# A change to a kernel

A Trainium2 kernel in raw Bass. Each change is traced through the code before it is run; then its result is given, and at the end why.

## The inputs

The reference program's inputs, by name, type and shape:

~~~text
dense_ctx: float32 [512, 16]
ids: int32 [512, 39]
tbl_0: float32 [1000, 16]
tbl_1: float32 [12500, 16]
tbl_2: float32 [1000, 16]
tbl_3: float32 [12500, 16]
tbl_4: float32 [12500, 16]
tbl_5: float32 [12500, 16]
tbl_6: float32 [125000, 16]
tbl_7: float32 [1250, 16]
tbl_8: float32 [125000, 16]
tbl_9: float32 [12500, 16]
tbl_10: float32 [1250, 16]
tbl_11: float32 [12500, 16]
tbl_12: float32 [125000, 16]
tbl_13: float32 [12500, 16]
tbl_14: float32 [1000, 16]
tbl_15: float32 [125000, 16]
tbl_16: float32 [125000, 16]
tbl_17: float32 [1000, 16]
tbl_18: float32 [1250, 16]
tbl_19: float32 [1250, 16]
tbl_20: float32 [125000, 16]
tbl_21: float32 [1000, 16]
tbl_22: float32 [125000, 16]
tbl_23: float32 [12500, 16]
tbl_24: float32 [125000, 16]
tbl_25: float32 [12500, 16]
tbl_26: float32 [1250, 16]
tbl_27: float32 [12500, 16]
tbl_28: float32 [12500, 16]
tbl_29: float32 [1000, 16]
tbl_30: float32 [1000, 16]
tbl_31: float32 [12500, 16]
tbl_32: float32 [125000, 16]
tbl_33: float32 [1000, 16]
tbl_34: float32 [1000, 16]
tbl_35: float32 [12500, 16]
tbl_36: float32 [1250, 16]
tbl_37: float32 [12500, 16]
tbl_38: float32 [125000, 16]
W_top1: float32 [272, 512]
b_top1: float32 [512]
W_top2: float32 [512, 256]
b_top2: float32 [256]
W_top3: float32 [256, 1]
L0_rec_W0: float32 [1521, 128]
L0_rec_W1: float32 [4992, 128]
~~~

## The kernel

This version passes the check below.

~~~python
from contextlib import ExitStack
import concourse.bass as bass
from concourse import mybir
F32 = mybir.dt.float32
F32R = mybir.dt.float32r
BF16 = mybir.dt.bfloat16
I32 = mybir.dt.int32
ALU = mybir.AluOpType
ACT = mybir.ActivationFunctionType
P = 128
B, NF, D, O = 512, 39, 16, 128
CTX, H1, H2 = 16, 512, 256
TILE = 128
TILES = B // TILE
PAIRS = NF * (NF + 1) // 2
KT = -(-PAIRS // P)
REM = PAIRS - (KT - 1) * P
LEAP = 32
R = 3 * NF
COLS = 512
GROUPS = TILE * D // COLS
GB = COLS // D
BB = P // D
SUB = GB // BB
MX = NF + 1
SELS = KT + 1
GS = TILES * GROUPS
M1, M2 = H1 // P, H2 // P
STEP = KT
BACK = STEP - 1
ROWS0 = 2 * NF
TURNED = R + BACK
WIN = BACK + NF + 2 * STEP
EARLY = 32
CHUNKS = 4
NR = 9
NL = 2
NE = 2
CH = GS * CHUNKS
SMALL = 1000
LOOK_T = 2
LOOK_S = 8
LOOK_P = SMALL // LOOK_S
PARTS = 3
def tiles_of(i):
    return (0,) if i == 0 else (2 * i - 1, 2 * i)
def right_index(c):
    return c // CHUNKS * (CHUNKS - 1) + max(c % CHUNKS - 1, 0)
def right_chunk(rc):
    return rc // (CHUNKS - 1) * CHUNKS + 1 + rc % (CHUNKS - 1)
def turns_first(q):
    return q % GROUPS == GROUPS - 1 and q < GS - 1
L2_SHARE = 6
def layer2_part(c):
    t, i = c // (GROUPS * CHUNKS) - 1, c % (GROUPS * CHUNKS) - (CHUNKS + 1)
    if t < 0 or t == TILES - 1 or i < 0:
        return None
    m0 = i * L2_SHARE
    return (t, m0, min(m0 + L2_SHARE, NF)) if m0 < NF else None
def mlp_tile(q):
    return q // GROUPS - 1 if q % GROUPS == GROUPS - 1 and q >= GROUPS else None
def turn_entries():
    tile = [[("tile", t, b) for b in range(4)] for t in range(TILES)]
    e = [[("e", q, 0)] for q in range(GS)]
    z = [[("z", q, j) for j in range(SUB)] for q in range(GS)]
    out = tile[0]
    for q in range(GS):
        out = out + (tile[q // GROUPS + 1] if turns_first(q) else []) + (z[q - 1] if q else []) + e[q]
    return out + z[GS - 1]
def field(m):
    return (m - BACK) % NF
def cin_tower(nc, A, out):
    ctx = ExitStack()
    with ctx:
        def sb(name, shape, dt=F32):
            return ctx.enter_context(nc.sbuf_tensor(name, shape, dt))
        def sem(name):
            return ctx.enter_context(nc.semaphore(name))
        def windows(ap, offset, *dims):
            return bass.AP(ap.tensor, ap.offset + offset, [ap.ap[0]] + [list(d) for d in dims])
        look = [f for f in range(NF) if A[f"tbl_{f}"].shape[0] == SMALL]
        NL1 = len(look)
        look_banks = [look[n:n + 4] for n in range(0, NL1, 4)]
        def gathered(t, f0, f1):
            return sum(1 for f in range(f0, f1) if t >= LOOK_T or f not in look)
        ident = sb("ident", [P, P])
        sel = sb("sel", [NF, SELS, P], BF16)
        pick = sb("pick", [NF, WIN], BF16)
        own = sb("own", [P, BB])
        shift = sb("shift", [NF, R])
        onehot = sb("onehot", [P, SELS, WIN], BF16)
        wr = sb("wr", [R, KT, O])
        w1 = sb("w1", [P, NF, O])
        wt1 = sb("wt1", [P, 2, H1])
        wt1_ctx = sb("wt1_ctx", [CTX, H1])
        wt2 = sb("wt2", [P, M1, H2])
        wt3 = sb("wt3", [P, M2])
        b1 = sb("b1", [P, M1])
        b2 = sb("b2", [P, M2])
        ctx_t = sb("ctx_t", [CTX, B])
        ids = sb("ids", [P, TILES, NF], I32)
        emb = sb("emb", [P, NE, NF * D])
        ext = sb("ext", [P, D, TURNED])
        turned_room = [sb(f"turned{p}", [P, GROUPS, COLS]) for p in range(2)]
        turned = [there[0:TURNED, :, :] for there in turned_room]
        left = [sb(f"left{p}", [R, COLS]) for p in range(NL)]
        prod0 = [sb(f"prod0{p}", [ROWS0, COLS]) for p in range(2)]
        right_all = sb("right", [P, NR * 2, COLS])
        right = [right_all[:, 2 * p:2 * p + 2, :] for p in range(NR)]
        x1_sb = [sb(f"x1_sb{p}", [P, SUB, O]) for p in range(2)]
        diag = [sb(f"diag{p}", [P, SUB, BB, MX]) for p in range(2)]
        z_all = sb("z_sb", [P, 2, MX, TILE])
        z_sb = [z_all[:, p] for p in range(2)]
        look_first = sb("look_first", [LOOK_P, 1], I32)
        look_first_f = sb("look_first_f", [LOOK_P, 1])
        ids_f = sb("ids_f", [P, LOOK_T, NF])
        z_room = [z_all[0:LOOK_P, p, :, :].rearrange("p m b -> p (m b)") for p in range(2)]
        look_tbl = z_room[1][:, 0:NL1 * LOOK_S * D].rearrange("p (n s d) -> p n s d", s=LOOK_S, d=D)
        look_ids = [there.rearrange("p (n b) -> p n b", b=TILE) for there in (
            z_room[1][:, NL1 * LOOK_S * D:NL1 * (LOOK_S * D + TILE)],
            turned_room[1][:, :, :].rearrange("p g c -> p (g c)")[0:LOOK_P, 0:NL1 * TILE])]
        look_parts = z_room[1][:, NL1 * (LOOK_S * D + TILE):NL1 * (LOOK_S * D + TILE) + NL1 * LOOK_S * PARTS * D // 2].bitcast(
            BF16).rearrange("p (n s a d) -> p n s a d", s=LOOK_S, a=PARTS, d=D)
        r2_sb = sb("r2_sb", [P, TILE])
        h1_sb = sb("h1_sb", [P, M1, TILE])
        h2_sb = sb("h2_sb", [P, M2, TILE])
        y_sb = sb("y_sb", [1, B])
        from_ctx = sb("from_ctx", [P, M1, B])
        h1_sum = sb("h1_sum", [P, M1, TILE])
        warm = sb("warm", [1, 1])
        spare = right_all[:, :, :].rearrange("p a b -> p (a b)")
        w0 = spare[:, 0:KT * O]
        w0_mirror = spare[:, KT * O:2 * KT * O]
        look_hot = z_room[0][:, 0:LOOK_S * NL1 * TILE // 2].bitcast(BF16).rearrange("p (s n b) -> p s n b", s=LOOK_S, b=TILE)
        w0_parts = sb("w0_parts", [P, KT, 2, O], F32R)
        place_all = sb("place", [P, 3, STEP * R], F32R)
        place = [place_all[:, p, :] for p in range(3)]
        bank = [ctx.enter_context(nc.psum_tensor(f"bank{n}", [P, 512], F32)) for n in range(8)]
        ps_x = bank[0:2]
        ps_turn = bank[2:5]
        ps_mlp = bank[5]
        ps_left = bank[6:8]
        ps_place = [bank[n][0:R, :].rearrange("r (k h o) -> r k h o", k=2, o=O) for n in range(4)]
        ps_look_ids = bank[4:7]
        ps_look = bank[4:6]
        ps_onehot = bank[7]
        ps_last1 = [bank[n][:, 0:TILE] for n in (6, 7, 0, 1)]
        ps_last2 = bank[2:2 + M2]
        ps_last_y = bank[4]
        turn_order = turn_entries()
        def turn_bank(*entry):
            return ps_turn[turn_order.index(entry) % 3]
        def x_bank(q):
            return ps_x[q % 2]
        s_ids = sem("s_ids")
        s_look_tbl = sem("s_look_tbl")
        s_look_first = sem("s_look_first")
        s_ids_f = sem("s_ids_f")
        s_look_ids = sem("s_look_ids")
        s_look_part = sem("s_look_part")
        s_look_rest = sem("s_look_rest")
        s_look_ids_sb = sem("s_look_ids_sb")
        s_look_hot = sem("s_look_hot")
        s_look = sem("s_look")
        s_look_emb = sem("s_look_emb")
        s_sel = sem("s_sel")
        s_ident = sem("s_ident")
        s_w0 = sem("s_w0")
        s_w1 = sem("s_w1")
        s_ctx_in = sem("s_ctx_in")
        s_wt = sem("s_wt")
        s_ps_onehot = sem("s_ps_onehot")
        s_onehot = sem("s_onehot")
        s_w0_sum = sem("s_w0_sum")
        s_w0_hi = sem("s_w0_hi")
        s_w0_lo = sem("s_w0_lo")
        s_twice = sem("s_twice")
        s_place = sem("s_place")
        s_placed = sem("s_placed")
        s_wr_a = sem("s_wr_a")
        s_wr_d = sem("s_wr_d")
        s_own = sem("s_own")
        s_ones = sem("s_ones")
        s_gather_early = [sem(f"s_gather_early{t}") for t in range(TILES)]
        s_gather = [sem(f"s_gather{t}") for t in range(TILES)]
        s_ext = sem("s_ext")
        s_turn = sem("s_turn")
        s_turned_a = sem("s_turned_a")
        s_turned_d = sem("s_turned_d")
        s_left_in = [sem(f"s_left_in{p}") for p in range(NL)]
        s_right_in = [sem(f"s_right_in{p}") for p in range(NR)]
        s_left_ps = sem("s_left_ps")
        s_shift = sem("s_shift")
        s_left_first = sem("s_left_first")
        s_prod = sem("s_prod")
        s_l1 = sem("s_l1")
        s_x1 = sem("s_x1")
        s_m = sem("s_m")
        s_diag = sem("s_diag")
        s_z = sem("s_z")
        s_z_sb = sem("s_z_sb")
        s_r2 = sem("s_r2")
        s_r2_sb = sem("s_r2_sb")
        s_ctx = sem("s_ctx")
        s_from_ctx = sem("s_from_ctx")
        s_h1_sum = sem("s_h1_sum")
        s_h1 = sem("s_h1")
        s_h1_sb = sem("s_h1_sb")
        s_h2 = sem("s_h2")
        s_h2_sb = sem("s_h2_sb")
        s_y = sem("s_y")
        s_y_sb = sem("s_y_sb")
        s_out = sem("s_out")
        block = ctx.enter_context(nc.Block())
        @block.sync
        def _(sp):
            sp.dma_start(ids[:, :, :], A["ids"].rearrange("(t p) f -> p t f", p=P)).then_inc(s_ids, 16)
            sp.dma_start(ident[:, :], A["ident"]).then_inc(s_ident, 16)
            sp.dma_start(sel[:, :, :], A["sel"][0:NF, :, :].bitcast(BF16)).then_inc(s_sel, 16)
            for j0, j1, f0 in ((0, BACK, NF - BACK), (BACK, BACK + NF, 0), (BACK + NF, WIN, 0)):
                sp.dma_start(pick[:, j0:j1], A["sel_m"][0:NF, f0:f0 + j1 - j0].bitcast(BF16)).then_inc(s_sel, 16)
            sp.dma_start(w0, A["w0"].rearrange("p k o -> p (k o)")).then_inc(s_w0, 16)
            sp.dma_start(w0_mirror, A["w0_mirror"].rearrange("p k o -> p (k o)")).then_inc(s_w0, 16)
            for n, f in enumerate(look):
                sp.dma_start(look_tbl[:, n, :, :], A[f"tbl_{f}"].rearrange("(p s) d -> p s d", s=LOOK_S)).then_inc(s_look_tbl, 16)
            sp.dma_start(wt1_ctx[:, :], A["wt1_ctx"]).then_inc(s_ctx_in, 16)
            sp.dma_start(ctx_t[:, :], A["ctx_t"]).then_inc(s_ctx_in, 16)
            sp.dma_start(b1[:, :], A["b1"]).then_inc(s_ctx_in, 16)
            sp.dma_start(w1[:, :, :], A["w1"]).then_inc(s_w1, 16)
            sp.dma_start(wt1[:, :, :], A["wt1"]).then_inc(s_wt, 16)
            sp.dma_start(wt2[:, :, :], A["wt2"]).then_inc(s_wt, 16)
            sp.dma_start(wt3[:, :], A["wt3"]).then_inc(s_wt, 16)
            sp.dma_start(b2[:, :], A["b2"]).then_inc(s_wt, 16)
            def load_left(q):
                t, g = divmod(q, GROUPS)
                if q > NL:
                    sp.wait_ge(s_left_ps, q - NL)
                for i in range(3):
                    sp.dma_start(left[q % NL][i * NF:(i + 1) * NF, :],
                                 turned[t % 2][BACK + STEP * i:BACK + STEP * i + NF, g, :],
                                 ).then_inc(s_left_in[q % NL], 16)
            def load_right(c):
                q, i = divmod(c, CHUNKS)
                t, g = divmod(q, GROUPS)
                rc = right_index(c)
                if rc >= NR:
                    sp.wait_ge(s_l1, right_chunk(rc - NR) + 1)
                for n, k in enumerate(tiles_of(i)):
                    sp.dma_start(right[rc % NR][0:R, n, :], turned[t % 2][k:k + R, g, :]).then_inc(s_right_in[rc % NR], 16)
            for q in range(GS):
                if q % GROUPS == 0:
                    sp.wait_ge(s_turned_a, 2 * (q // GROUPS + 1))
                    sp.wait_ge(s_turned_d, 2 * (q // GROUPS + 1))
                if q > 0:
                    load_left(q)
                for i in range(1, CHUNKS):
                    load_right(q * CHUNKS + i)
            sp.wait_ge(s_y_sb, TILES)
            sp.dma_start(out.rearrange("b o -> o b"), y_sb[:, :]).then_inc(s_out, 16)
            sp.wait_ge(s_out, 16)
        @block.gpsimd
        def _(pool):
            nc.gpsimd.iota(look_first[:, :], pattern=[[0, 1]], base=0, channel_multiplier=LOOK_S).then_inc(s_look_first, 1)
            pool.wait_ge(s_ids, 16)
            for t in range(TILES):
                if t >= NE:
                    pool.wait_ge(s_ext, 3 * (t - NE + 1))
                for f in range(NF):
                    if gathered(t, f, f + 1) == 0:
                        continue
                    nc.gpsimd.indirect_dma_start(
                        out=emb[:, t % NE, f * D:(f + 1) * D], out_offset=None, in_=A[f"tbl_{f}"],
                        in_offset=bass.IndirectOffsetOnAxis(ap=ids[:, t, f:f + 1], axis=0),
                    ).then_inc(s_gather_early[t] if f < EARLY else s_gather[t], 16)
        def take_turned(copy, t, b):
            return copy(turned[t % 2][:, :, :].rearrange("r g (j d b) -> r d (g j) b", d=D, b=BB)[:, b * 4:(b + 1) * 4, :, :],
                        turn_bank("tile", t, b)[0:TURNED, :].rearrange("r (d n b) -> r d n b", d=4, b=BB))
        @block.scalar
        def _(act):
            def extend(t, f0, f1):
                fields = emb[:, t % NE, :].rearrange("p (f d) -> p d f", d=D)
                thrice = ext[:, :, BACK:TURNED].rearrange("p d (i f) -> p i d f", i=3)
                nc.scalar.copy(thrice[:, :, :, f0:f1], fields[:, :, f0:f1].unsqueeze(1).to_broadcast([P, 3, D, f1 - f0]),
                               ).then_inc(s_ext, 1)
            def extend_early(t):
                if t:
                    act.wait_ge(s_turn, 4 * t)
                if t < LOOK_T:
                    act.wait_ge(s_look_emb, (t + 1) * NL1)
                act.wait_ge(s_gather_early[t], 16 * gathered(t, 0, EARLY))
                extend(t, 0, EARLY)
            def extend_late(t):
                act.wait_ge(s_gather[t], 16 * gathered(t, EARLY, NF))
                extend(t, EARLY, NF)
                nc.scalar.copy(ext[:, :, 0:BACK], emb[:, t % NE, :].rearrange("p (f d) -> p d f", d=D)[:, :, NF - BACK:NF],
                               ).then_inc(s_ext, 1)
            def take_turned_a(t):
                for b in (0, 2):
                    act.wait_ge(s_turn, 4 * t + b + 1)
                    take_turned(nc.scalar.copy, t, b).then_inc(s_turned_a, 1)
            def take_left(q):
                act.wait_ge(s_left_in[q % NL], 48 * ((q + 1) // NL))
                if q >= 2:
                    act.wait_ge(s_prod, (q - 1) * CHUNKS)
                nc.scalar.copy(ps_left[q % 2][0:R, :], left[q % NL][0:R, :]).then_inc(s_left_ps, 1)
            def take_x1(q):
                act.wait_ge(s_l1, (q + 1) * CHUNKS)
                nc.scalar.copy(x1_sb[q % 2][:, :, :],
                               x_bank(q)[:, :].rearrange("p (j o) -> p j o", j=SUB)).then_inc(s_x1, 1)
            def take_z(q, j):
                act.wait_ge(s_z, q * SUB + j + 1)
                t, g = divmod(q, GROUPS)
                b0 = g * GB + j * BB
                nc.scalar.copy(z_sb[t % 2][:, :, b0:b0 + BB].rearrange("n m b -> n b m"),
                               turn_bank("z", q, j)[:, 0:BB * MX].rearrange("n (b m) -> n b m", m=MX)).then_inc(s_z_sb, 1)
            def take_r2(t):
                act.wait_ge(s_r2, t + 1)
                nc.scalar.copy(r2_sb[:, :], ps_mlp[:, 0:TILE]).then_inc(s_r2_sb, 1)
            def take_h1(t):
                act.wait_ge(s_h1_sum, t + 1)
                nc.scalar.activation(h1_sb[:, :, :], h1_sum[:, :, :], ACT.Relu).then_inc(s_h1_sb, 1)
            def take_h2(t):
                act.wait_ge(s_h2, t + 1)
                for m in range(M2):
                    last = nc.scalar.activation(h2_sb[:, m, :], ps_mlp[:, m * TILE:(m + 1) * TILE], ACT.Relu,
                                                bias=b2[:, m:m + 1])
                last.then_inc(s_h2_sb, 1)
            def take_y(t):
                act.wait_ge(s_y, t + 1)
                nc.scalar.copy(y_sb[:, t * TILE:(t + 1) * TILE], ps_mlp[0:1, 0:TILE]).then_inc(s_y_sb, 1)
            act.wait_ge(s_ids, 16)
            nc.scalar.copy(warm[:, :], ids[0:1, 0, 0:1])
            for t in range(LOOK_T):
                act.wait_ge(s_look_ids, (t + 1) * NL1)
                for n, fields in enumerate(look_banks):
                    nc.scalar.copy(look_ids[t][:, 4 * n:4 * n + len(fields), :],
                                   ps_look_ids[n][0:LOOK_P, 0:len(fields) * TILE].rearrange("p (n b) -> p n b", b=TILE),
                                   ).then_inc(s_look_ids_sb, 1)
            act.wait_ge(s_look_tbl, 16 * NL1)
            for i in range(PARTS):
                if i:
                    act.wait_ge(s_look_rest, i)
                nc.scalar.copy(look_parts[:, :, :, i, :], look_tbl[:, :, :, :]).then_inc(s_look_part, 1)
            act.wait_ge(s_w0_sum, 1)
            nc.scalar.copy(w0_parts[:, :, 0, :], w0.rearrange("p (k o) -> p k o", o=O)).then_inc(s_w0_hi, 1)
            act.wait_ge(s_ctx_in, 16 * 3)
            for m in range(M1):
                act.wait_ge(s_ctx, m + 1)
                nc.scalar.activation(from_ctx[:, m, :], bank[m][:, :], ACT.Identity,
                                     bias=b1[:, m:m + 1]).then_inc(s_from_ctx, 1)
            act.wait_ge(s_ident, 16)
            for i in range(3):
                there, off = shift[:, i * NF:(i + 1) * NF], BACK + STEP * i
                nc.scalar.copy(there[:, 0:NF - off], ident[0:NF, off:NF])
                nc.scalar.copy(there[:, NF - off:NF], ident[0:NF, 0:off]).then_inc(s_shift, 1)
            extend_early(0)
            act.wait_ge(s_placed, 2 * KT)
            for n, ps in enumerate(ps_place):
                k0, k1 = 2 * n, min(2 * n + 2, KT)
                nc.scalar.copy(wr[:, k0:k1, :], ps[:, 0:k1 - k0, 0, :]).then_inc(s_wr_a, 1)
            extend_late(0)
            take_turned_a(0)
            act.wait_ge(s_wt, 16 * 4)
            for q in range(GS):
                for i in range(CHUNKS):
                    c = q * CHUNKS + i
                    before = layer2_part(c - 1) if c else None
                    if before and before[2] == NF:
                        take_r2(before[0])
                    if i == 0 and turns_first(q):
                        extend_late(q // GROUPS + 1)
                    if q > 0 and i == 0:
                        take_x1(q - 1)
                    if i == 0 and turns_first(q):
                        take_turned_a(q // GROUPS + 1)
                    if q > 0 and mlp_tile(q - 1) is not None and i == 0:
                        take_h2(mlp_tile(q - 1))
                    if i == 1 and q < GS - 1:
                        take_left(q + 1)
                    if q > 0 and 1 <= i < 3:
                        take_z(q - 1, 2 * i - 2)
                        take_z(q - 1, 2 * i - 1)
                    if q > 0 and mlp_tile(q - 1) is not None and i == 2:
                        take_y(mlp_tile(q - 1))
                    if mlp_tile(q) is not None and i == 2:
                        take_h1(mlp_tile(q))
                    if i == CHUNKS - 1 and turns_first(q + 1):
                        extend_early((q + 1) // GROUPS + 1)
            take_x1(GS - 1)
            take_h2(TILES - 2)
            take_y(TILES - 2)
            for j in range(SUB):
                take_z(GS - 1, j)
            take_r2(TILES - 1)
            for m in range(M1):
                act.wait_ge(s_h1, TILES - 1 + m + 1)
                nc.scalar.activation(h1_sb[:, m, :], ps_last1[m], ACT.Relu, bias=b1[:, m:m + 1]).then_inc(s_h1_sb, 1)
            for m in range(M2):
                act.wait_ge(s_h2, TILES - 1 + m + 1)
                nc.scalar.activation(h2_sb[:, m, :], ps_last2[m][:, 0:TILE], ACT.Relu,
                                     bias=b2[:, m:m + 1]).then_inc(s_h2_sb, 1)
            act.wait_ge(s_y, TILES)
            nc.scalar.copy(y_sb[:, B - TILE:B], ps_last_y[0:1, 0:TILE]).then_inc(s_y_sb, 1)
        @block.vector
        def _(dve):
            def take_turned_d(t):
                for b in (1, 3):
                    dve.wait_ge(s_turn, 4 * t + b + 1)
                    take_turned(nc.vector.tensor_copy, t, b).then_inc(s_turned_d, 1)
            def multiply(c):
                if c >= CH:
                    return
                q, i = divmod(c, CHUNKS)
                t, g = divmod(q, GROUPS)
                if i == 0:
                    if q:
                        dve.wait_ge(s_left_ps, q)
                    else:
                        dve.wait_ge(s_left_first, 1)
                    if q >= 2:
                        dve.wait_ge(s_l1, (q - 2) * CHUNKS + 1)
                    nc.vector.tensor_tensor(prod0[q % 2][:, :], turned[t % 2][0:ROWS0, g, :], ps_left[q % 2][0:ROWS0, :],
                                            ALU.mult).then_inc(s_prod, 1)
                    return
                rc = right_index(c)
                dve.wait_ge(s_right_in[rc % NR], 32 * (rc // NR + 1))
                nc.vector.tensor_tensor(right[rc % NR][0:R], right[rc % NR][0:R],
                                        ps_left[q % 2][0:R, :].unsqueeze(1).to_broadcast([R, 2, COLS]),
                                        ALU.mult).then_inc(s_prod, 1)
            def spread(q, j):
                if j == 0:
                    dve.wait_ge(s_m, q + 1)
                if q >= 2:
                    dve.wait_ge(s_z, (q - 2) * SUB + j + 1)
                e_m = turn_bank("e", q, 0)[:, j * NF:(j + 1) * NF].unsqueeze(1)
                nc.vector.tensor_tensor(diag[q % 2][:, j, :, 0:NF], e_m.to_broadcast([P, BB, NF]),
                                        own[:, :].unsqueeze(2).to_broadcast([P, BB, NF]),
                                        ALU.mult).then_inc(s_diag, 1)
            def add_ctx(t):
                dve.wait_ge(s_h1, t + 1)
                nc.vector.tensor_tensor(h1_sum[:, :, :], ps_mlp[:, :].rearrange("p (m b) -> p m b", m=M1),
                                        from_ctx[:, :, t * TILE:(t + 1) * TILE], ALU.add).then_inc(s_h1_sum, 1)
            def meet(k2):
                r = P if k2 < KT - 1 else REM
                for n, (a, b) in enumerate(((0, k2 + 1), (k2 + 1, 0))):
                    e = 2 * k2 + n
                    if e >= 3:
                        dve.wait_ge(s_placed, e - 2)
                    to = place[e % 3][0:r, :]
                    last = nc.vector.tensor_tensor(to.rearrange("p (k i m) -> p k i m", k=STEP, i=3),
                                                   windows(onehot[0:r, a, :], BACK, (0, STEP), (STEP, 3), (1, NF)),
                                                   windows(ps_onehot[0:r, b * WIN:(b + 1) * WIN], 0,
                                                           (1, STEP), (0, 3), (1, NF)), ALU.mult)
                    if n:
                        last.then_inc(s_twice, 1)
                        dve.wait_ge(s_twice, k2 + 1)
                        last = nc.vector.tensor_tensor(to[:, BACK * R:BACK * R + NF], to[:, BACK * R:BACK * R + NF].bitcast(F32),
                                                       to[:, BACK * R:BACK * R + NF].bitcast(F32), ALU.subtract)
                    last.then_inc(s_place, 1)
            def compare(t, n):
                nc.vector.tensor_scalar(look_hot[:, n, :, :], look_ids[t][:, :, :], float(n), look_first_f[:, :],
                                        ALU.subtract, ALU.is_equal).then_inc(s_look_hot, 1)
            def take_look(t):
                dve.wait_ge(s_look, t + 1)
                for n, f in enumerate(look):
                    nc.vector.tensor_reduce(emb[:, t, f * D:(f + 1) * D],
                                            ps_look[t][:, n * PARTS * D:(n + 1) * PARTS * D].rearrange("b (a d) -> b d a", d=D),
                                            mybir.AxisListType.X, ALU.add).then_inc(s_look_emb, 1)
            dve.wait_ge(s_ids, 16)
            nc.vector.tensor_copy(ids_f[:, :, :], ids[:, 0:LOOK_T, :]).then_inc(s_ids_f, 1)
            dve.wait_ge(s_look_first, 1)
            nc.vector.tensor_copy(look_first_f[:, :], look_first[:, :]).then_inc(s_ids_f, 1)
            dve.wait_ge(s_ident, 16)
            nc.vector.tensor_reduce(own[:, :], ident[:, :].rearrange("p (d c) -> p c d", c=BB), mybir.AxisListType.X,
                                    ALU.add).then_inc(s_own, 1)
            dve.wait_ge(s_own, 1)
            for p in range(2):
                nc.vector.tensor_copy(diag[p][:, :, :, NF:MX],
                                      own[:, :].unsqueeze(1).unsqueeze(3).to_broadcast([P, SUB, BB, 1]),
                                      ).then_inc(s_ones, 1)
            dve.wait_ge(s_ps_onehot, 1)
            nc.vector.tensor_copy(onehot[:, :, :], ps_onehot[:, 0:SELS * WIN].rearrange("p (k f) -> p k f", f=WIN),
                                  ).then_inc(s_onehot, 1)
            dve.wait_ge(s_look_ids_sb, len(look_banks))
            dve.wait_ge(s_ids_f, 2)
            for n in range(LOOK_S):
                compare(0, n)
            for i in range(PARTS - 1):
                dve.wait_ge(s_look_part, i + 1)
                if i == 0:
                    dve.wait_ge(s_look_tbl, 16 * NL1)
                nc.vector.tensor_tensor(look_tbl[:, :, :, :], look_tbl[:, :, :, :], look_parts[:, :, :, i, :],
                                        ALU.subtract).then_inc(s_look_rest, 1)
            dve.wait_ge(s_w0, 16 * 2)
            nc.vector.tensor_tensor(w0, w0, w0_mirror, ALU.add).then_inc(s_w0_sum, 1)
            dve.wait_ge(s_onehot, 1)
            meet(0)
            dve.wait_ge(s_w0_hi, 1)
            dve.wait_ge(s_w0_sum, 1)
            nc.vector.tensor_tensor(w0_parts[:, :, 1, :], w0.rearrange("p (k o) -> p k o", o=O),
                                    w0_parts[:, :, 0, :].bitcast(F32), ALU.subtract).then_inc(s_w0_lo, 1)
            for k2 in range(1, KT):
                meet(k2)
                if k2 == 2:
                    take_look(0)
            dve.wait_ge(s_placed, 2 * KT)
            for n, ps in enumerate(ps_place):
                k0, k1 = 2 * n, min(2 * n + 2, KT)
                dve.wait_ge(s_wr_a, n + 1)
                nc.vector.tensor_tensor(wr[:, k0:k1, :], wr[:, k0:k1, :], ps[:, 0:k1 - k0, 1, :], ALU.add).then_inc(s_wr_d, 1)
            dve.wait_ge(s_look_ids_sb, 2 * len(look_banks))
            for n in range(LOOK_S // 2):
                compare(1, n)
            take_turned_d(0)
            dve.wait_ge(s_from_ctx, M1)
            for c in range(3):
                multiply(c)
            for q in range(GS):
                for i in range(CHUNKS):
                    c = q * CHUNKS + i
                    if q > 0 and i == 0:
                        for j in range(SUB):
                            spread(q - 1, j)
                    if i == 0 and turns_first(q):
                        take_turned_d(q // GROUPS + 1)
                    if i == 2 and mlp_tile(q) is not None:
                        add_ctx(mlp_tile(q))
                    multiply(c + 3)
                    if q == 0:
                        compare(1, LOOK_S // 2 + i)
                    if q == 1 and i == 3:
                        take_look(1)
            for j in range(SUB):
                spread(GS - 1, j)
        @block.tensor
        def _(pe):
            def take_turn(*entry):
                e = turn_order.index(entry)
                if e >= 3:
                    kind, n, j = turn_order[e - 3]
                    if kind == "tile":
                        pe.wait_ge(s_turned_d if j % 2 else s_turned_a, 2 * n + j // 2 + 1)
                    elif kind == "e":
                        pe.wait_ge(s_diag, (n + 1) * SUB)
                    else:
                        pe.wait_ge(s_z_sb, n * SUB + j + 1)
                return turn_bank(*entry)
            def turn_tile(t):
                for b in range(4):
                    ps = take_turn("tile", t, b)
                    if b == 0:
                        pe.wait_ge(s_ext, 3 * (t + 1))
                    for d in range(4):
                        last = nc.tensor.transpose(ps[0:TURNED, d * TILE:(d + 1) * TILE], ext[:, b * 4 + d, :], ident[:, :])
                    last.then_inc(s_turn, 1)
            def layer1(c):
                q, i = divmod(c, CHUNKS)
                x = x_bank(q)
                r = R if i else ROWS0
                if i == 0 and q >= 2:
                    pe.wait_ge(s_x1, q - 1)
                pe.wait_ge(s_prod, c + 1)
                for n, k in enumerate(tiles_of(i)):
                    prod = right[right_index(c) % NR][0:r, n, :] if i else prod0[q % 2][:, :]
                    for j in range(SUB):
                        last = nc.tensor.matmul(x[:, j * O:(j + 1) * O], prod[:, j * P:(j + 1) * P], wr[0:r, k, :],
                                                start=(k == 0 and j == 0), stop=(k == KT - 1 and j == SUB - 1))
                last.then_inc(s_l1, 1)
            def turn_e(q):
                t, g = divmod(q, GROUPS)
                ps = take_turn("e", q, 0)
                for j in range(SUB):
                    last = nc.tensor.transpose(ps[:, j * NF:(j + 1) * NF], turned[t % 2][0:NF, g, j * P:(j + 1) * P],
                                               ident[0:NF, 0:NF])
                last.then_inc(s_m, 1)
            def interact(q, j):
                if j == 0:
                    pe.wait_ge(s_x1, q + 1)
                pe.wait_ge(s_diag, q * SUB + j + 1)
                nc.tensor.matmul(take_turn("z", q, j)[:, 0:BB * MX], x1_sb[q % 2][:, j, :],
                                 diag[q % 2][:, j, :, :].rearrange("p b m -> p (b m)"),
                                 start=True, stop=True).then_inc(s_z, 1)
            def layer2(t, m0, m1):
                if m0 == 0:
                    pe.wait_ge(s_z_sb, (t + 1) * (GROUPS * SUB))
                    if t:
                        pe.wait_ge(s_y_sb, t)
                for m in range(m0, m1):
                    last = nc.tensor.matmul(ps_mlp[:, 0:TILE], w1[:, field(m), :], z_sb[t % 2][:, m, :],
                                            start=(m == 0), stop=(m == NF - 1))
                if m1 == NF:
                    last.then_inc(s_r2, 1)
            def hidden1(t):
                pe.wait_ge(s_r2_sb, t + 1)
                for m in range(M1):
                    o, w = ps_mlp[:, m * TILE:(m + 1) * TILE], slice(m * P, (m + 1) * P)
                    nc.tensor.matmul(o, wt1[:, 0, w], z_sb[t % 2][:, NF, :], start=True, stop=False)
                    last = nc.tensor.matmul(o, wt1[:, 1, w], r2_sb[:, :], start=False, stop=True)
                last.then_inc(s_h1, 1)
            def hidden2(t):
                pe.wait_ge(s_h1_sb, t + 1)
                for m in range(M2):
                    for c in range(M1):
                        last = nc.tensor.matmul(ps_mlp[:, m * TILE:(m + 1) * TILE], wt2[:, c, m * P:(m + 1) * P],
                                                h1_sb[:, c, :], start=(c == 0), stop=(c == M1 - 1))
                last.then_inc(s_h2, 1)
            def output(t):
                pe.wait_ge(s_h2_sb, t + 1)
                for c in range(M2):
                    last = nc.tensor.matmul(ps_mlp[0:1, 0:TILE], wt3[:, c:c + 1], h2_sb[:, c, :],
                                            start=(c == 0), stop=(c == M2 - 1))
                last.then_inc(s_y, 1)
            def broadcast_ids(t):
                for n, f in enumerate(look):
                    nc.tensor.matmul(ps_look_ids[n // 4][0:LOOK_P, n % 4 * TILE:(n % 4 + 1) * TILE],
                                     ids_f[:, t, f:f + 1].to_broadcast([P, LOOK_P]), ident[:, :],
                                     start=True, stop=True).then_inc(s_look_ids, 1)
            def look_up(t):
                for i in range(LOOK_S):
                    pe.wait_ge(s_look_hot, t * LOOK_S + i + 1)
                    for n in range(NL1):
                        last = nc.tensor.matmul(ps_look[t][:, n * PARTS * D:(n + 1) * PARTS * D], look_hot[:, i, n, :],
                                                look_parts[:, n, i, :, :].rearrange("p a d -> p (a d)"),
                                                start=(i == 0 and n == 0), stop=(i == LOOK_S - 1 and n == NL1 - 1))
                last.then_inc(s_look, 1)
            pe.wait_ge(s_ident, 16)
            pe.wait_ge(s_ids_f, 2)
            broadcast_ids(0)
            pe.wait_ge(s_sel, 16 * 4)
            for k in range(SELS):
                last = nc.tensor.matmul(ps_onehot[:, k * WIN:(k + 1) * WIN], sel[:, k, :], pick[:, :],
                                        start=True, stop=True)
            last.then_inc(s_ps_onehot, 1)
            pe.wait_ge(s_look_ids_sb, len(look_banks))
            broadcast_ids(1)
            pe.wait_ge(s_ctx_in, 16 * 3)
            for m in range(M1):
                nc.tensor.matmul(bank[m][:, :], wt1_ctx[:, m * P:(m + 1) * P], ctx_t[:, :],
                                 start=True, stop=True).then_inc(s_ctx, 1)
            pe.wait_ge(s_look_ids_sb, 2 * len(look_banks))
            pe.wait_ge(s_look_part, PARTS)
            look_up(0)
            pe.wait_ge(s_from_ctx, M1)
            pe.wait_ge(s_w0_lo, 1)
            for e in range(2 * KT):
                k2 = e // 2
                r = P if k2 < KT - 1 else REM
                pe.wait_ge(s_place, e + 1)
                for k in range(KT):
                    last = nc.tensor.matmul(ps_place[k // 2][:, k % 2].rearrange("r h o -> r (h o)"),
                                            place[e % 3][0:r, k * R:(k + 1) * R],
                                            w0_parts[0:r, k2, :, :].rearrange("p h o -> p (h o)"),
                                            start=(e == 0 and k % 2 == 0),
                                            stop=(e == 2 * KT - 1 and (k % 2 == 1 or k == KT - 1)))
                last.then_inc(s_placed, 1)
            pe.wait_ge(s_ident, 16)
            pe.wait_ge(s_ones, 2)
            pe.wait_ge(s_wr_d, len(ps_place))
            turn_tile(0)
            pe.wait_ge(s_shift, 3)
            pe.wait_ge(s_turned_a, 2)
            pe.wait_ge(s_turned_d, 2)
            nc.tensor.matmul(ps_left[0][0:R, :], shift[:, :], turned[0][0:NF, 0, :], start=True, stop=True).then_inc(s_left_first, 1)
            pe.wait_ge(s_w1, 16)
            pe.wait_ge(s_wt, 16 * 4)
            for q in range(GS):
                for i in range(CHUNKS):
                    c = q * CHUNKS + i
                    layer1(c)
                    if i == 0 and turns_first(q):
                        turn_tile(q // GROUPS + 1)
                    if q == 1 and i == 0:
                        look_up(1)
                    if q > 0 and 1 <= i < 3:
                        interact(q - 1, 2 * i - 2)
                        interact(q - 1, 2 * i - 1)
                    if i == 3:
                        turn_e(q)
                    part = layer2_part(c)
                    if part:
                        layer2(*part)
                    if i == 1 and mlp_tile(q) is not None:
                        hidden1(mlp_tile(q))
                    if i == 3 and mlp_tile(q) is not None:
                        hidden2(mlp_tile(q))
                    if i == 1 and q > 0 and mlp_tile(q - 1) is not None:
                        output(mlp_tile(q - 1))
            t = TILES - 1
            w1_part = [slice(m * P, (m + 1) * P) for m in range(M1)]
            for m in range(M1 - 1):
                nc.tensor.matmul(ps_last1[m], wt1_ctx[:, w1_part[m]], ctx_t[:, t * TILE:B], start=True, stop=False)
            output(TILES - 2)
            for j in range(SUB):
                interact(GS - 1, j)
            nc.tensor.matmul(ps_last1[M1 - 1], wt1_ctx[:, w1_part[M1 - 1]], ctx_t[:, t * TILE:B], start=True, stop=False)
            layer2(t, 0, NF)
            for m in range(M1):
                nc.tensor.matmul(ps_last1[m], wt1[:, 0, w1_part[m]], z_sb[t % 2][:, NF, :], start=False, stop=False)
            pe.wait_ge(s_r2_sb, TILES)
            for m in range(M1):
                nc.tensor.matmul(ps_last1[m], wt1[:, 1, w1_part[m]], r2_sb[:, :], start=False, stop=True).then_inc(s_h1, 1)
            for m in range(M2):
                for c in range(M1):
                    if m == 0:
                        pe.wait_ge(s_h1_sb, TILES - 1 + c + 1)
                    last = nc.tensor.matmul(ps_last2[m][:, 0:TILE], wt2[:, c, m * P:(m + 1) * P], h1_sb[:, c, :],
                                            start=(c == 0), stop=(c == M1 - 1))
                last.then_inc(s_h2, 1)
            for c in range(M2):
                pe.wait_ge(s_h2_sb, TILES - 1 + c + 1)
                last = nc.tensor.matmul(ps_last_y[0:1, 0:TILE], wt3[:, c:c + 1], h2_sb[:, c, :],
                                        start=(c == 0), stop=(c == M2 - 1))
            last.then_inc(s_y, 1)
_TABLES = [f"tbl_{f}" for f in range(NF)]
def _places():
    return ([[(row, k)] for k in range(KT - 1) for row in range(P)]
            + [[(row + LEAP * place, KT - 1) for place in range(3)] for row in range(REM)])
def _left(row):
    low = 3 * LEAP
    return row % LEAP if row < low else LEAP + (row - low) % (NF - LEAP)
_PAIRS = [(m, n) for n in range(NF) for m in range(n + 1)]
def _first_order():
    return {place: pair for pair, places in zip(_PAIRS, _places()) for place in places}
def _shared_order():
    room = [[] for _ in range(NF)]
    for places in _places():
        room[_left(places[0][0])].append(places)
    taken = [[] for _ in range(NF)]
    def put(pair, tried):
        for m in pair:
            if m not in tried:
                tried.add(m)
                if len(taken[m]) < len(room[m]):
                    taken[m].append(pair)
                    return True
                for other in list(taken[m]):
                    if put(other, tried):
                        taken[m].remove(other)
                        taken[m].append(pair)
                        return True
        return False
    for pair in _PAIRS:
        placed = put(pair, set())
        assert placed
    return {place: (left, n if m == left else m) for left in range(NF)
            for (m, n), places in zip(taken[left], room[left]) for place in places}
def _laid_out(inputs):
    import numpy as np
    a = {name: np.ascontiguousarray(inputs[name]) for name in ["ids"] + _TABLES}
    c = {}
    w = np.asarray(inputs["L0_rec_W0"])
    orders = {"w0": _shared_order(), "w0f": _first_order()}
    for name, order in orders.items():
        rows = np.zeros((P, KT, O), w.dtype)
        mirror = np.zeros((P, KT, O), w.dtype)
        for (row, k), (m, n) in order.items():
            rows[row, k] = w[m * NF + n]
            if m != n:
                mirror[row, k] = w[n * NF + m]
        a[name], a[name + "_mirror"] = rows, mirror
    a["w1"] = np.ascontiguousarray(np.asarray(inputs["L0_rec_W1"]).reshape(NF, O, O).transpose(1, 0, 2))
    wt1 = np.asarray(inputs["W_top1"])
    a["wt1"] = np.ascontiguousarray(wt1[:2 * O].reshape(2, P, H1).transpose(1, 0, 2))
    a["wt1_ctx"] = np.ascontiguousarray(wt1[2 * O:])
    a["wt2"] = np.ascontiguousarray(np.asarray(inputs["W_top2"]).reshape(M1, P, H2).transpose(1, 0, 2))
    a["wt3"] = np.ascontiguousarray(np.asarray(inputs["W_top3"]).reshape(M2, P).T)
    a["b1"] = np.ascontiguousarray(np.asarray(inputs["b_top1"]).reshape(M1, P).T)
    a["b2"] = np.ascontiguousarray(np.asarray(inputs["b_top2"]).reshape(M2, P).T)
    a["ctx_t"] = np.ascontiguousarray(np.asarray(inputs["dense_ctx"]).T)
    one = 0x3F80
    sel = np.zeros((R, SELS, P), np.uint16)
    sel_first = np.zeros((R, 2 * KT, P), np.uint16)
    for part in range(3):
        for row in range(P):
            sel[part * NF + _left(row), 0, row] = one
        for (row, k), pair in orders["w0"].items():
            sel[part * NF + pair[1], k + 1, row] = one
        for (row, k), pair in orders["w0f"].items():
            sel_first[part * NF + pair[1], k, row] = one
            sel_first[part * NF + pair[0], KT + k, row] = one
    c["sel"], c["sel_first"] = sel, sel_first
    sel_m = np.zeros((R, NF), np.uint16)
    for row in range(R):
        sel_m[row, row % NF] = one
    c["sel_m"] = sel_m
    own = np.zeros((P, BB), np.float32)
    own[np.arange(P), np.arange(P) // D] = 1
    c["own"] = own
    c["ident"] = np.eye(P, dtype=np.float32)
    c["ident16"] = np.eye(P, dtype=np.uint16) * one
    a.update(c)
    return a
def kernel(**inputs):
    import concourse.bacc as _bacc
    from concourse.bass_utils import run_bass_kernel_spmd as _run
    nc = _bacc.Bacc("TRN2", target_bir_lowering=False, num_devices=1)
    arrays, args = {}, {}
    for name, a in _laid_out(inputs).items():
        arrays[f"in_{name}"] = a
        args[name] = nc.dram_tensor(f"in_{name}", a.shape, mybir.dt.from_np(a.dtype), kind="ExternalInput").ap()
    y = nc.dram_tensor("out_y", (B, 1), F32, kind="ExternalOutput").ap()
    cin_tower(nc, args, y)
    return _run(nc, [arrays], core_ids=[0]).results[0]["out_y"]
~~~

## The check

Each version is built for the chip and then run in the instruction-level simulator with its race detector on. The run must end, and the outputs must be finite and agree with the reference within bounds. A version can fail by a data race, a semaphore race, a deadlock, NaN or inf, wrong values, a read of memory that it has not written, or a refusal by the build. The simulator fills memory that was never written with NaN and refuses most reads of bytes that still belong to an earlier tile.

## Change 1, to the kernel above

~~~diff
--- before.py
+++ after.py
@@ -22,6 +22,9 @@
 GB = COLS // D
 BB = P // D
 SUB = GB // BB
+HALVES = 2
+HB = BB // HALVES
+HP = P // HALVES
 MX = NF + 1
 SELS = KT + 1
 GS = TILES * GROUPS
@@ -86,7 +89,7 @@
         ident = sb("ident", [P, P])
         sel = sb("sel", [NF, SELS, P], BF16)
         pick = sb("pick", [NF, WIN], BF16)
-        own = sb("own", [P, BB])
+        own = sb("own", [P, HB])
         shift = sb("shift", [NF, R])
         onehot = sb("onehot", [P, SELS, WIN], BF16)
         wr = sb("wr", [R, KT, O])
@@ -108,7 +111,7 @@
         right_all = sb("right", [P, NR * 2, COLS])
         right = [right_all[:, 2 * p:2 * p + 2, :] for p in range(NR)]
         x1_sb = [sb(f"x1_sb{p}", [P, SUB, O]) for p in range(2)]
-        diag = [sb(f"diag{p}", [P, SUB, BB, MX]) for p in range(2)]
+        diag = [sb(f"diag{p}", [P, SUB, HB, MX]) for p in range(2)]
         z_all = sb("z_sb", [P, 2, MX, TILE])
         z_sb = [z_all[:, p] for p in range(2)]
         look_first = sb("look_first", [LOOK_P, 1], I32)
@@ -273,8 +276,8 @@
                         in_offset=bass.IndirectOffsetOnAxis(ap=ids[:, t, f:f + 1], axis=0),
                     ).then_inc(s_gather_early[t] if f < EARLY else s_gather[t], 16)
         def take_turned(copy, t, b):
-            return copy(turned[t % 2][:, :, :].rearrange("r g (j d b) -> r d (g j) b", d=D, b=BB)[:, b * 4:(b + 1) * 4, :, :],
-                        turn_bank("tile", t, b)[0:TURNED, :].rearrange("r (d n b) -> r d n b", d=4, b=BB))
+            return copy(turned[t % 2][:, :, :].rearrange("r g (j d b) -> r d (g j) b", d=D, b=HB)[:, b * 4:(b + 1) * 4, :, :],
+                        turn_bank("tile", t, b)[0:TURNED, :].rearrange("r (d n b) -> r d n b", d=4, b=HB))
         @block.scalar
         def _(act):
             def extend(t, f0, f1):
@@ -433,8 +436,8 @@
                 if q >= 2:
                     dve.wait_ge(s_z, (q - 2) * SUB + j + 1)
                 e_m = turn_bank("e", q, 0)[:, j * NF:(j + 1) * NF].unsqueeze(1)
-                nc.vector.tensor_tensor(diag[q % 2][:, j, :, 0:NF], e_m.to_broadcast([P, BB, NF]),
-                                        own[:, :].unsqueeze(2).to_broadcast([P, BB, NF]),
+                nc.vector.tensor_tensor(diag[q % 2][:, j, :, 0:NF], e_m.to_broadcast([P, HB, NF]),
+                                        own[:, :].unsqueeze(2).to_broadcast([P, HB, NF]),
                                         ALU.mult).then_inc(s_diag, 1)
             def add_ctx(t):
                 dve.wait_ge(s_h1, t + 1)
@@ -471,12 +474,12 @@
             dve.wait_ge(s_look_first, 1)
             nc.vector.tensor_copy(look_first_f[:, :], look_first[:, :]).then_inc(s_ids_f, 1)
             dve.wait_ge(s_ident, 16)
-            nc.vector.tensor_reduce(own[:, :], ident[:, :].rearrange("p (d c) -> p c d", c=BB), mybir.AxisListType.X,
+            nc.vector.tensor_reduce(own[:, :], ident[:, :].rearrange("p (d c) -> p c d", c=HB), mybir.AxisListType.X,
                                     ALU.add).then_inc(s_own, 1)
             dve.wait_ge(s_own, 1)
             for p in range(2):
                 nc.vector.tensor_copy(diag[p][:, :, :, NF:MX],
-                                      own[:, :].unsqueeze(1).unsqueeze(3).to_broadcast([P, SUB, BB, 1]),
+                                      own[:, :].unsqueeze(1).unsqueeze(3).to_broadcast([P, SUB, HB, 1]),
                                       ).then_inc(s_ones, 1)
             dve.wait_ge(s_ps_onehot, 1)
             nc.vector.tensor_copy(onehot[:, :, :], ps_onehot[:, 0:SELS * WIN].rearrange("p (k f) -> p k f", f=WIN),
@@ -577,9 +580,12 @@
                 if j == 0:
                     pe.wait_ge(s_x1, q + 1)
                 pe.wait_ge(s_diag, q * SUB + j + 1)
-                nc.tensor.matmul(take_turn("z", q, j)[:, 0:BB * MX], x1_sb[q % 2][:, j, :],
-                                 diag[q % 2][:, j, :, :].rearrange("p b m -> p (b m)"),
-                                 start=True, stop=True).then_inc(s_z, 1)
+                z = take_turn("z", q, j)
+                for h in range(HALVES):
+                    rows = slice(h * HP, (h + 1) * HP)
+                    last = nc.tensor.matmul(z[:, h * HB * MX:(h + 1) * HB * MX], x1_sb[q % 2][rows, j, :],
+                                            diag[q % 2][rows, j, :, :].rearrange("p b m -> p (b m)"), start=True, stop=True)
+                last.then_inc(s_z, 1)
             def layer2(t, m0, m1):
                 if m0 == 0:
                     pe.wait_ge(s_z_sb, (t + 1) * (GROUPS * SUB))
~~~

### Trace

1. The diff in order.
 - Constants: `HALVES = 2`, `HB = 4`, `HP = 64`.
 - `own` goes from [128, 8] to [128, 4].
 - `diag0/1` go from [128, 4, 8, 40] to [128, 4, 4, 40].
 - `take_turned` splits both sides with `b=HB`; it touches `turned` and the "tile" turn banks.
 - `spread` broadcasts over 4 instead of 8; it touches `diag`, `own` and the "e" turn bank.
 - The `own` reduction uses `c=HB`.
 - The ones column of `diag` uses `HB`.
 - `interact` makes two matmuls per (q, j), on partitions 0..63 and 64..127, into one "z" turn bank, and increments `s_z` once.

2. Shapes in `take_turned`. The constants are GROUPS = 4, COLS = 512, GB = 32, SUB = 4. With b = 4 and d = 16, `(j d b)` gives j = 8 and a stride of 64. Since 8*64 = 512, `(g j)` merges to 32 blocks. The source `(d n b)` with d = 4 and b = 4 gives n = 32. Both sides are [117, 4, 32, 4], so the shapes agree.

3. What does a column of `turned` now mean? Sample s goes to g = s // 32, block (s % 32) // 4, and column block*64 + d*4 + s%4. For s = 0, the columns are 0, 4, ..., 60. For s = 4, they are 64, 68, ..., 124. For s = 127, g = 3, block 7, columns 451, 455, ..., 511. The 512 columns of each group are covered once. `left`, `right`, the `shift` matmul and `prod0` act column by column, so every operand keeps the same column meaning.

4. Does `own` select the right sample? `ident` viewed as `(d c)` with c = 4 has d = 32, and the sum is 1 where p % 4 == c. Row 5 gives column 1; row 69 also gives column 1. A contraction over all 128 rows would mix samples 1 and 5, but the new matmuls each contract 64 rows. With h = 0, rows 1, 5, ..., 61 are exactly the 16 d values of sample 1. With h = 1, rows 65, ..., 125 are those of sample 5. The sum is correct.

5. Does `take_z` find the samples where it looks? It reads `[:, 0:BB * MX]`, 320 columns, as (b m) with m = 40. Half 0 writes columns 0..159 and half 1 writes 160..319, so b = h*4 + c. The destination is `b0 = g * GB + j * BB`, and g*32 + j*8 + h*4 + c equals (block 2j + h)*4 + c. For q = 0, j = 3, h = 1, c = 3 that is sample 31. The arithmetic matches.

6. Who writes `diag` before its read? `spread` writes m = 0..38 on all 128 partitions for four b. The `tensor_copy` writes m = 39 for both p, and `pe.wait_ge(s_ones, 2)` covers it. `own` is read after `dve.wait_ge(s_own, 1)`. No byte of the smaller shape is missing. SBUF use only shrinks.

7. Semaphore counts. `interact(q, j)` still adds one to `s_z`, now on the second matmul. `take_z` waits for q*4 + j + 1 and `spread` for (q-2)*4 + j + 1. The Trainium skill's TensorE page states that matmuls start and complete in program order, so the increment on the half-1 matmul covers half 0 as well. `take_turn` is called once per pair and the entry list is unchanged, so the bank rotation and the waits for reuse hold. There is no cycle here.

8. Does the second `start=True` destroy half 0? It clears the written-bits over the bank and quadrants, but not the data. Half 0 is a complete group with `stop=True` and nothing adds to it later. Columns 0..159 keep their values.

9. Operand legality. Both operands start at partition 0 or at partition 64, with 64 partitions each. The moving side has 160 fp32 elements and the output is 160 fp32 within one 512-word bank. `(b m)` merges with stride 40. All of this is legal.

10. What do the two neighbours on TensorE do in the array? K = 64 on partitions 0..63 uses row tile 0; K = 64 on partitions 64..127 uses row tile 64. The output spans 128 partitions for both, in one bank. For q = 0, `turn_order` holds 4 tiles, then e0, e1 and z(0,0) at index 4 + 2 - 1: index 4 is ("e",0,0), index 5 is ("z",0,0), so z(0,0) is in `ps_turn[2]`, bank 4. Both halves write bank 4, all four quadrants. Nothing lies between them: `take_turn` is called before the loop, and the loop has no wait.

11. Does program order close this? The skill's tiling part says that matmuls on distinct row groups run concurrently, their starts about 4 ns apart, and the PSUM page says that different row tiles may not access one bank at the same time and that software must synchronise them. It was measured as a PSUM collision from 4 fp32 columns upward; here there are 160 each. Order of completion does not separate the writes, and disjoint columns do not help, because the conflict is per bank and quadrant.

12. Did the former code have this pattern? `interact` used all 128 rows. `layer1` has 78 or 117 rows, above 64, hence the full array height. The 39-row transposes, the `sel` matmuls and the 16-row context matmuls all start at partition 0. The pair in step 10 is the first with two different row tiles in one bank.

13. How often does it occur? For every q from 0 to 15 and j from 0 to 3, 64 pairs, each adjacent in the queue. The first comes at q = 1, i = 1, before the first output exists.

14. Weighing. Layout, values, counts and initialisation hold. The one fault is the adjacent pair of writes from row tiles 0 and 64 into one bank, with no wait between. It would be reported as a PSUM bank conflict. What stays uncertain is whether the race detector models TensorE against itself across row tiles; if it does not, the results are correct and the version passes. The forecast is a bank conflict.

Verdict before the run: it fails with a data race (chance of passing: 35 in 100).

### Result

The version failed with a data race.

~~~text
PsumBankConflict: PSUM bank conflict (core 0): PE WRITE(bank4) and the earlier PE WRITE(bank4) both use PSUM bank 4, partitions 0-31, and nothing orders them: the earlier instruction is PE instruction #334 and engine PE is only synchronized with PE instructions through #249. PSUM collision: two Tensor Engine matmuls from different row tiles (stationary operands at SBUF partitions 0 and 64, tiling mode 64x128) write the same PSUM bank quadrant (partitions 0-127 and 0-127) without ordering. The PE array runs different row tiles of one tiling mode concurrently; on trn2 this is NRT error 1004 (PSUM_COLLISION) at 4 or more fp32 columns per matmul and silently wrong sums at 1-2 columns.
Prior Instruction I-1837 :  PE Matmult wait:S[s_turned_a]>=2 out=[dt.float32@bank4_set:[[512, 128], [1, 160]]] in=[dt.float32@diag0_set:[[640, 64], [1, 160]], dt.float32@x1_sb0_set:[[512, 64], [1, 128]]] start_tensor_calc=True stop_tensor_calc=True tile_size=(64, 128) tile_position=(0, 0) 
Current Instruction I-1838 :  PE Matmult out=[dt.float32@bank4_set+160:[[512, 128], [1, 160]]] in=[dt.float32@diag0_set+40960:[[640, 64], [1, 160]], dt.float32@x1_sb0_set+32768:[[512, 64], [1, 128]]] start_tensor_calc=True stop_tensor_calc=True tile_size=(64, 128) tile_position=(64, 0)  update:S[s_z]++1
~~~

## Trying a fix

Steps 10 and 11 found this fault: I-1837 reads partitions 0-63, I-1838 partitions 64-127, and both write bank 4. The second is ordered only through PE #249, the first is #334. A completion wait between the halves must supply the missing order.

~~~diff
--- before.py
+++ after.py
@@ -201,4 +201,5 @@
         s_m = sem("s_m")
         s_diag = sem("s_diag")
+        s_z_half = sem("s_z_half")
         s_z = sem("s_z")
         s_z_sb = sem("s_z_sb")
@@ -586,4 +587,7 @@
                     last = nc.tensor.matmul(z[:, h * HB * MX:(h + 1) * HB * MX], x1_sb[q % 2][rows, j, :],
                                             diag[q % 2][rows, j, :, :].rearrange("p b m -> p (b m)"), start=True, stop=True)
+                    if h == 0:
+                        last.then_inc(s_z_half, 1)
+                        pe.wait_ge(s_z_half, q * SUB + j + 1)
                 last.then_inc(s_z, 1)
             def layer2(t, m0, m1):
~~~

Each half-0 matmul adds one to `s_z_half`, and the wait for `q * SUB + j + 1` counts all such additions so far, so half 1 starts after half 0 has landed. The next increment follows that wait, so the semaphore cannot race, and the awaited matmul is already issued, so no cycle arises. `s_z` keeps its counts. Later entries of `turn_order` on the bank already wait in `take_turn`. A hidden value fault in the new layout is the remaining risk, and a small one. Chance of passing: 93 in 100.

The patched version passed the check.

The run confirms that the wait on `s_z_half` supplies the missing order and that the outputs agree with the reference; the patched version was not run on a chip. The patch cures the fault. It gives up the overlap of the two halves of each (q, j), while the smaller `diag` and the 64-row contractions stay. A separate bank for each half, with `take_z` and the entries of `turn_order` adapted, is another place to mend.

## Why change 1 failed

The rule is in the Trainium skill's PSUM page and in the message: different row tiles of one tiling mode run concurrently and may not write the same bank and quadrant at once. Before the change, one matmul over 128 rows, in a single row tile, wrote each "z" bank.

A chip would be harmed: the page gives error 1004 as measured at 4 or more fp32 columns, and each matmul here writes 160.

The trace in hindsight. Steps 10 and 11 decided it, and the run bore them out.

Step 10 is false in "holds 4 tiles, then e0, e1 and z(0,0)": `out + (tile...) + z[q - 1] + e[q]`, in short, puts the four z entries of q = 0 at 5 to 8 and ("e",1,0) at 9. Its index 5 for z(0,0) and bank 4 are right, and the printed wait `s_turned_a>=2` agrees with the reuse of entry 2.

Step 2 is false in its partition count: `TURNED = R + BACK` is 117 + 6 = 123, so both sides of `take_turned` are [123, 4, 32, 4], not [117, 4, 32, 4]. The shapes still agree, so its conclusion stands.

The failing run settles the doubt of step 14: the checker does compare TensorE with itself across row tiles. That run stopped before the outputs could be compared. The patched version keeps the layout of steps 2 to 5 and gave outputs within bounds.

To carry over. When a matmul is split over K into different row tiles of one tiling mode, such as halves at partitions 0 and 64, check that no two of them write the same PSUM bank and quadrant without a completion wait or an explicit drain that orders them. Disjoint columns and in-order completion do not replace it.
